# A change to a kernel

A Trainium2 kernel in raw Bass. Each change is traced through the code before it is run; then its result is given, and at the end why.

## The inputs

The reference program's inputs, by name, type and shape:

~~~text
x: float32 [16, 128, 256]
ctx_2048: float32 [16, 128, 256]
pos_BxS2: int32 [16, 128]
itok_BxS_4096_4607: int32 [16, 128]
L0_attn_wq: float32 [256, 256]
L0_attn_bq: float32 [256]
L0_attn_wk: float32 [256, 256]
L0_attn_bk: float32 [256]
L0_attn_wv: float32 [256, 256]
L0_attn_bv: float32 [256]
L0_attn_wo: float32 [256, 256]
L0_attn_bo: float32 [256]
L0_xattn_ssm_kernel: float32 [16, 256]
L0_xattn_D: float32 [16]
L0_ffn_gate_w: float32 [8, 256]
L0_ffn_w13: float32 [8, 512, 256]
L0_ffn_w2: float32 [8, 256, 256]
L0_ffn_sw1: float32 [256, 256]
L0_ffn_sw2: float32 [256, 256]
L0_ffn_sw3: float32 [256, 256]
L0_ffn_expert_bias: float32 [8]
L1_attn_Wq: float32 [256, 256]
L1_attn_Wk: float32 [256, 256]
L1_attn_Wv: float32 [256, 256]
L1_attn_Wo: float32 [256, 256]
L1_xattn_Wq: float32 [2048, 256]
L1_xattn_Wk: float32 [512, 256]
L1_xattn_Wv: float32 [512, 256]
L1_xattn_Wo: float32 [256, 2048]
L1_xattn_q_norm_w: float32 [128]
L1_xattn_k_norm_w: float32 [128]
L1_ffn_gate_w: float32 [16, 256]
L1_ffn_expert_gate_up: float32 [16, 352, 256]
L1_ffn_expert_down: float32 [16, 256, 176]
L1_ffn_shared_gate_up: float32 [1408, 256]
L1_ffn_shared_down: float32 [256, 704]
L1_ffn_shared_gate_vec: float32 [1, 256]
~~~

## The kernel

This version passes the check below. Parts that the changes do not touch are left out, as marked.

~~~python
from contextlib import ExitStack
import numpy as np
import concourse.bass as bass
from concourse import mybir
F32 = mybir.dt.float32
BF16 = mybir.dt.bfloat16
I32 = mybir.dt.int32
U32 = mybir.dt.uint32
ALU = mybir.AluOpType
ACT = mybir.ActivationFunctionType
AX = mybir.AxisListType
P = 128
NB = 16
D = 256
KC = D // P
NH = 16
LN_EPS = 1e-5
class Chain:
    def __init__(self, eng, sem, per, first=0):
        self.eng, self.sem, self.per, self.first = eng, sem, per, first
# ... lines 21 to 31 left out
        self.sem = ctx.enter_context(nc.semaphore(name + "_loaded"))
# ... lines 33 to 85 left out
    def sem(name):
        made.append(nc.alloc_semaphore(prefix + "_" + name))
        return made[-1]
# ... lines 89 to 97 left out
def layer_norm_stats(nc, link, r, stats, mv, ve, fence):
    link(nc.vector.bn_stats(stats[:, :], r))
    nc.vector.sem_inc(fence, 1)
    link(nc.vector.bn_aggr(mv[:, :], stats[:, :]))
    return nc.vector.tensor_scalar(ve[:, :], mv[:, 1:2], LN_EPS, None, ALU.add)
class ZeroRows:
    def __init__(self, nc, ctx, name, dram, rows, n):
        self.sem = ctx.enter_context(nc.semaphore(name + "_zeroed"))
# ... lines 106 to 110 left out
class Sorted:
# ... lines 112 to 125 left out
    def mark(self, nc, link, iota, idxf, between=None):
# ... lines 127 to 131 left out
        with nc.allow_low_precision(reason="the sums are 0 or 1"):
            link(nc.vector.tensor_reduce(self.mask[:, 4:4 + NB, :], self.oh.rearrange("p k b e -> p b e k"), AX.X, ALU.add))
# ... lines 134 to 144 left out
    def place(self, nc, link, ps_rank, ps_count, between=None):
# ... lines 146 to 149 left out
        for i, d in enumerate(self.steps):
# ... lines 151 to 158 left out
        link(nc.vector.tensor_reduce(self.slot.rearrange("p k b -> p (k b)"), self.slots.rearrange("p k b e -> p (k b) e"), AX.X, ALU.add))
        return nc.vector.tensor_copy(self.slot_u[:], self.slot[:])
    def experts(self, nc, link, number):
        E, T = self.E, self.T
        link(nc.vector.tensor_tensor(self.past[:], number[0:1, 0:T].unsqueeze(2).to_broadcast([1, T, E]),
                                     self.upto[0:1, :].unsqueeze(1).to_broadcast([1, T, E]), ALU.is_ge))
        link(nc.vector.tensor_reduce(self.expf[:], self.past[:], AX.X, ALU.add))
# ... lines 166 to 170 left out
def mx_scales(nc, link, v, amax, scale, inv):
    link(nc.vector.tensor_reduce(amax, v, AX.X, ALU.max, apply_absolute_value=True))
# ... lines 173 to 182 left out
def attention_stage(nc, g, name, w, biases, causal, to_conv, ahead, mxw=None):
    HD = D // NH
    X, ident = g["X"], g["ident"]
    with ExitStack() as ctx:
        sb = lambda n, s, dt=F32: ctx.enter_context(nc.sbuf_tensor(f"{name}_{n}", s, dt))
        sem = stage_semaphores(nc, ctx, name)
# ... lines 189 to 201 left out
        sums = [sb(f"sums{u}", [P, NH]) for u in range(2)]
# ... lines 203 to 209 left out
        stats, mv, ve, rstd = sb("stats", [P, 6]), sb("mv", [P, 2]), sb("ve", [P, 1]), sb("rstd", [P, 1])
# ... lines 211 to 223 left out
        ve_ready, rstd_ready, xn_ready, x_out = sem("ve_ready"), sem("rstd_ready"), sem("xn_ready"), sem("x_out")
        nT_done, nT_in, zeros_set = sem("nT_done"), sem("nT_in"), sem("zeros_set")
        dback, fence = sem("dve_back"), sem("fence")
        PG = NH // 4
        GROUPS = (0, 2, 1, 3)
# ... lines 229 to 238 left out
        with nc.Block() as block:
            @block.sync
            def _(sp):
                def row(b):
                    sp.wait_ge(xT_done, b)
                    sp.dma_start(xs[:], X[:, b, :]).then_inc(xs_in, 16)
# ... lines 245 to 266 left out
            def _(pe):
                pe.wait_ge(w.sem, w.total)
                pe.wait_ge(zeros_set, 1)
                def x_transposed(b):
                    pe.wait_ge(xs_in, 16 * b + 16)
                    pe.wait_ge(v_in, b)
                    for c in range(KC):
                        m = nc.tensor.transpose(ps_xv[:, 0, c * P:(c + 1) * P], xs[:, c * P:(c + 1) * P], ident[:])
                    m.then_inc(xT_done, 1)
                def project(b):
# ... lines 277 to 280 left out
                    for i, k in enumerate(("wq", "wk")):
# ... lines 282 to 304 left out
                def probs_transposed(b, i):
# ... lines 306 to 308 left out
                    for e in range(4):
                        m = nc.tensor.transpose(pT_bank[i % 2][:, e, :], prob[:, 4 * GROUPS[i] + e, :], ident[:])
# ... lines 311 to 325 left out
                def sums_transposed(b):
                    pe.wait_ge(spread_ready, b + 1)
                    for c in range(KC):
                        m = nc.tensor.transpose(ps_o[:, 1, c, :], spread[:, 8 * c:8 * c + 8, :].rearrange("p h d -> p (h d)"), ident[:])
# ... lines 330 to 338 left out
                def result_transposed(b, u):
# ... lines 340 to 342 left out
                    for c in range(KC):
                        m = nc.tensor.transpose(ps_o[:, 1, c, :], xn[u][:, c * P:(c + 1) * P], ident[:])
# ... lines 345 to 373 left out
            def _(act):
# ... lines 375 to 381 left out
                def queries(b):
                    act.wait_ge(qk_done, b + 1)
                    act.wait_ge(s_done, b)
                    for c in range(KC):
                        if biases:
                            m = nc.scalar.activation(qT[:, c, :], ps_qk[:, 0, c, :], ACT.Identity, bias=bqs[:, c:c + 1],
# ... lines 388 to 391 left out
                def exps(b, u, i):
# ... lines 393 to 395 left out
                    for e in range(4):
                        h, bank, at = 4 * GROUPS[i] + e, r + e // 2, 2 * c + e % 2
                        m = nc.scalar.activation(prob[:, h, :], ps_s[:, bank, at, :], ACT.Exp,
                                                 bias=nmax[:, bank, at:at + 1], accum_out=sums[u][:, h:h + 1])
# ... lines 400 to 438 left out
            def _(dve):
# ... lines 440 to 449 left out
                cb = Chain(dve, dback, 2)
# ... lines 451 to 475 left out
                def row_max(b):
                    dve.wait_ge(s_done, b + 1)
                    for i in range(2):
                        nc.vector.tensor_reduce(nmax[:, 2 * i:2 * i + 2], ps_s[:, 2 * i:2 * i + 2], AX.X, ALU.max,
                                                negate=True).then_inc(max_ready, 1)
                def reciprocals(b, u):
                    dve.wait_ge(p_ready, PG * b + PG)
                    dve.wait_ge(spread_ready, b)
                    nc.vector.reciprocal(rec[:], sums[u][:]).then_inc(rec_ready, 1)
# ... lines 485 to 489 left out
                def result(b, u):
                    cb.start(b)
                    dve.wait_ge(y_done, b + 1)
                    nc.vector.tensor_tensor(res[:], ps_y[:, 0, :], X[:, b, :], ALU.add).then_inc(y_read, 1)
                    dve.wait_ge(y_read, b + 1)
                    layer_norm_stats(nc, cb.link, res[:], stats, mv, ve, fence).then_inc(ve_ready, 1)
                    dve.wait_ge(rstd_ready, b + 1)
                    if to_conv:
                        dve.wait_ge(nT_done, count(b - 1))
                        nc.vector.tensor_scalar(xn[u][:], res[:], mv[:, 0:1], rstd[:, 0:1], ALU.subtract,
                                                ALU.mult).then_inc(xn_ready, 1)
                    nc.vector.tensor_scalar(X[:, b, :], res[:], mv[:, 0:1], rstd[:, 0:1], ALU.subtract,
                                            ALU.mult).then_inc(x_out, 1)
                    dve.wait_ge(x_out, b + 1)
                    cb.end()
# ... lines 505 to 537 left out
            def _(pool):
# ... lines 539 to 550 left out
                def period(k, u, has):
# ... lines 552 to 557 left out
                    if has(-1):
                        pool.wait_ge(ve_ready, k)
                        nc.gpsimd.tensor_tensor(rstd[:, 0:1], ve[:, 0:1], g["mhalf"][:, 0:1], ALU.pow).then_inc(rstd_ready, 1)
                periods(pool, period, *span)
def conv_stage(nc, g, w, th):
    H, I = 16, 8
    N = I * I * NB
    X, ident, QT, xT, gate = g["X"], g["ident"], g["QT"], g["xT"], w["gate"]
    with ExitStack() as ctx:
        sb = lambda n, s, dt=F32: ctx.enter_context(nc.sbuf_tensor(f"conv_{n}", s, dt))
        sem = stage_semaphores(nc, ctx, "conv")
# ... lines 569 to 574 left out
        res, mv, ve, rstd = ([sb(f"{n}{u}", shape) for u in range(2)] for n, shape in (
            ("res", [P, D]), ("mv", [P, 2]), ("ve", [P, 1]), ("rstd", [P, 1])))
        stats = sb("stats", [P, 6])
# ... lines 578 to 585 left out
        ve_ready, rstd_ready, x_out, chain = sem("ve_ready"), sem("rstd_ready"), sem("x_out"), sem("dve_steps")
        fence = sem("fence")
        rT_done, xT_in, l_done = sem("rT_done"), sem("xT_in"), sem("l_done")
        with nc.Block() as block:
            @block.gpsimd
            def _(pool):
# ... lines 592 to 602 left out
                def row(b, u):
                    pool.wait_ge(ve_ready, b + 1)
                    pool.wait_ge(x_out, count(b - 1))
                    nc.gpsimd.tensor_tensor(rstd[u][:, 0:1], ve[u][:, 0:1], g["mhalf"][:, 0:1], ALU.pow).then_inc(rstd_ready, 1)
                rounds2(pool, row, nothing)
            @block.tensor
            def _(pe):
# ... lines 610 to 624 left out
                def row(b, u):
                    pe.wait_ge(res_in, count(b - 1))
                    for c in range(KC):
                        m = nc.tensor.transpose(yT[u][:, c * P:(c + 1) * P], outT[:, c, b, :], ident[:])
                    m.then_inc(oT_done, 1)
                def route(b, u):
                    pe.wait_ge(x_out, b + 1)
                    pe.wait_ge(xT_in, count(b - 1))
                    for c in range(KC):
                        m = nc.tensor.transpose(rT[u][:, c, :], X[:, b, c * P:(c + 1) * P], ident[:])
# ... lines 635 to 661 left out
            def _(dve):
                dve.wait_ge(w.sem, w.total)
                cr = Chain(dve, chain, 2)
                def head_pair(k):
                    for u in range(2):
# ... lines 667 to 672 left out
                        for c in range(KC):
                            dve.wait_ge(y_read, 2 * h + c + 1)
                            nc.vector.tensor_reduce(outT[:, c, :, bass.ds(h * I, I)].rearrange("p b j -> p j b"), prod[c][:],
                                                    AX.X, ALU.add).then_inc(out_ready, 1)
                each(dve, head_pair, H // 2)
                def front(b, u):
                    cr.start(b)
                    dve.wait_ge(oT_done, b + 1)
                    nc.vector.tensor_tensor(res[u][:], yT[u], X[:, b, :], ALU.add).then_inc(res_in, 1)
                    dve.wait_ge(res_in, b + 1)
                    dve.wait_ge(rstd_ready, count(b - 1))
                    layer_norm_stats(nc, cr.link, res[u][:], stats, mv[u], ve[u], fence).then_inc(ve_ready, 1)
                    cr.end()
                def back(b, u):
                    dve.wait_ge(rstd_ready, b + 1)
                    nc.vector.tensor_scalar(X[:, b, :], res[u][:], mv[u][:, 0:1], rstd[u][:, 0:1], ALU.subtract,
# ... lines 689 to 697 left out
def mx_limits(nc, link, v, amax, least, most):
    link(nc.vector.tensor_reduce(amax, v, AX.X, ALU.max, apply_absolute_value=True))
# ... lines 700 to 711 left out
def sparse_mx_stage(nc, g, w, th, q, w13q, w2q, pos_dram, cos_t, sin_t, marks_dram, zeroed, xbuf, ybuf, ahead):
    E, K, F = MXE, MXK, D
    QROWS, NPAIR = 2, NB // 2
    FIRST, DEPTH, GAP = 8, 8, 5
    T, G = 4, MXTILES // 4
    NX = QROWS * K * D // MXBL
    X, ident, ident_b = g["X"], g["ident"], g["ident_b"]
    with ExitStack() as ctx:
        sb = lambda n, s, dt=F32: ctx.enter_context(nc.sbuf_tensor(f"mx_{n}", s, dt))
        bank = [ctx.enter_context(nc.psum_tensor(f"mx_bank{i}", [P, 512], F32)) for i in (0, 1, 4, 5, 6, 7)]
        bank16 = [ctx.enter_context(nc.psum_tensor(f"mx_half{i}", [P, 8, P], BF16)) for i in range(2)]
        sem = stage_semaphores(nc, ctx, "mx")
        sw13, sw2, ebias = w["sw13"], w["sw2"], w["ebias"]
        xT = g["xT"]
        acc = xT.rearrange("p b c s -> p b (c s)")
# ... lines 727 to 747 left out
        got = [a[:, K * i:K * (i + 1), :] for a in hv + hm for i in range(T // K)]
        stats, mv, ve, rstd = sb("stats", [P, 6]), sb("mv", [P, NB, 2]), sb("ve", [P, NB]), sb("rstd", [P, NB])
        ps_rank = bank[3][:, 0:NB * E].rearrange("p (b e) -> p b e", e=E)
        ps_count = bank[2][:, 0:E]
        ps_t = bank[0][:, 0:F].rearrange("p (c s) -> p c s", c=F // P)
        ps_sy = bank[1][:, 0:D]
        ps_h = [bank[i] for i in (4, 5, 0, 1)]
        ps_x, ps_q = bank16
        ps_y = [bank[2 + u].rearrange("p (t d) -> p t d", t=2) for u in range(2)]
# ... lines 757 to 761 left out
        up_done, ssilu, sh_ready, sT_done, sT_in, sy_done, acc_ready = (
            sem("up_done"), sem("ssilu"), sem("sh_ready"), sem("sT_done"), sem("sT_in"), sem("sy_done"), sem("acc_ready"))
# ... lines 764 to 769 left out
        got_in = [sem(f"got_in{i}") for i in range(DEPTH)]
        sums, ve_ready, rstd_ready, x_out, dback, fence = (
            sem("sums"), sem("ve_ready"), sem("rstd_ready"), sem("x_out"), sem("dve_back"), sem("fence"))
# ... lines 773 to 783 left out
        with nc.Block() as block:
            @block.sync
            def _(sp):
# ... lines 787 to 799 left out
                def values(b):
                    sp.dma_start(got[b % DEPTH][:], ybuf[MXSPARE + b * P * K:MXSPARE + (b + 1) * P * K, :].rearrange(
                        "(p k) d -> p k d", k=K)).then_inc(got_in[b % DEPTH], 16)
# ... lines 803 to 805 left out
                for b in range(NB):
                    if b >= DEPTH:
                        sp.wait_ge(sums, K * (b - DEPTH + 1))
                    values(b)
            @block.tensor
            def _(pe):
# ... lines 812 to 823 left out
                def shared_transposed(r):
                    pe.wait_ge(sh_ready, r + 1)
                    for c in range(F // P):
                        m = nc.tensor.transpose(ps_t[:, c, :], sh[r % 2][:, c * P:(c + 1) * P], ident[:])
                    m.then_inc(sT_done, 1)
                def shared_down(r):
                    pe.wait_ge(sT_in, r + 1)
                    pe.wait_ge(acc_ready, r)
# ... lines 832 to 892 left out
                shared_rows(0, FIRST)
                pe.wait_ge(wt_in, WG)
                pe.wait_ge(map_ready, 1)
                pe.wait_ge(sh_ready, FIRST)
                pe.wait_ge(acc_ready, FIRST)
                all_groups()
                pe.wait_ge(h_ready, MXTILES)
                shared_rows(FIRST, NB)
            @block.scalar
            def _(act):
# ... lines 903 to 906 left out
                def tables():
                    act.wait_ge(angles_ready, 1)
                    nc.scalar.activation(cosv, cosv, ACT.Sin, bias=quarter[:, 0:1], scale=-1.0)
# ... lines 910 to 918 left out
                def weighted(i):
                    act.wait_ge(topn_ready, 1)
                    act.wait_ge(xq_ready, count(i - 1))
                    for r in range(QROWS):
                        b = QROWS * i + r
                        for k in range(K):
                            m = nc.scalar.activation(xv[i % 2][:, r, k, :], X[:, b, :], ACT.Copy, scale=topn[:, k, b:b + 1])
# ... lines 926 to 948 left out
                for i in range(NPAIR + 1):
                    if i < NPAIR:
                        weighted(i)
                    if i < FIRST:
# ... lines 953 to 956 left out
                for r in range(FIRST, NB + 1):
                    if r < NB:
                        shared_silu(r)
                    if r > FIRST:
# ... lines 961 to 963 left out
            def _(dve):
# ... lines 965 to 999 left out
                ch.link(nc.vector.tensor_reduce(top.rearrange("p k b -> p (k b)"), order.slots.rearrange("p k b e -> p (k b) e"), AX.X, ALU.add))
# ... lines 1001 to 1026 left out
                def accumulate(r):
                    dve.wait_ge(sy_done, r + 1)
                    nc.vector.tensor_tensor(acc[:, r, :], ps_sy, X[:, r, :], ALU.add).then_inc(acc_ready, 1)
# ... lines 1030 to 1057 left out
                cb = Chain(dve, dback, 2 * NB)
                def combine(b):
                    dve.wait_ge(acc_ready, b + 1)
                    dve.wait_ge(got_in[b % DEPTH], 16 * (b // DEPTH + 1))
                    for k in range(K):
                        nc.vector.tensor_tensor(acc[:, b, :], acc[:, b, :], got[b % DEPTH][:, k, :], ALU.add).then_inc(sums, 1)
                        dve.wait_ge(sums, K * b + k + 1)
                    layer_norm_stats(nc, cb.link, acc[:, b, :], stats, mv[:, b, :], ve[:, b:b + 1], fence).then_inc(ve_ready, 1)
                def normalise(b):
                    dve.wait_ge(rstd_ready, b + 1)
                    nc.vector.tensor_scalar(X[:, b, :], acc[:, b, :], mv[:, b, 0:1], rstd[:, b:b + 1], ALU.subtract,
                                            ALU.mult).then_inc(x_out, 1)
                for i in range(NPAIR):
                    shared_hidden(i)
                    quantise(i)
                    if i:
                        accumulate(i - 1)
                accumulate(FIRST - 1)
                dve.wait_ge(xq_ready, NPAIR)
# ... lines 1077 to 1079 left out
                cb.start(0)
                done = 0
                for r in range(FIRST, NB):
                    shared_hidden(r)
                    if r - FIRST + GAP < 8:
                        angles(r - FIRST + GAP)
                    if r > FIRST:
                        accumulate(r - 1)
# ... lines 1088 to 1092 left out
                accumulate(NB - 1)
# ... lines 1094 to 1097 left out
                cb.end()
                dve.wait_ge(x_out, NB)
            @block.gpsimd
            def _(pool):
# ... lines 1102 to 1124 left out
                for b in range(NB):
                    pool.wait_ge(ve_ready, b + 1)
                    nc.gpsimd.tensor_tensor(rstd[:, b:b + 1], ve[:, b:b + 1], g["mhalf"][:, 0:1], ALU.pow).then_inc(rstd_ready, 1)
# ... lines 1128 to 1152 left out
def cross_stage(nc, g, w, ctx_rows, cos_t, sin_t, ahead):
    H, KH, HD, HF = 16, 4, RHD, RHD // 2
    REP, NG, NT, NP_ = H // KH, KH, 2, H // 2
    EPS, SCALE = 1e-6, float(np.float32(1.0) / np.sqrt(np.float32(HD)))
    X, ident = g["X"], g["ident"]
    with ExitStack() as ctx:
# ... lines 1159 to 1174 left out
        mx, nb, sums, rsum = sb("mx", [P, H]), sb("nb", [P, H]), sb("sums", [P, H]), sb("rsum", [P, H])
# ... lines 1176 to 1178 left out
        stats, mv, ve, rstd = sb("stats", [P, 6]), sb("mv", [P, 2]), sb("ve", [P, 1]), sb("rstd", [P, 1])
# ... lines 1180 to 1185 left out
        sem = stage_semaphores(nc, ctx, "x")
        S = {n: sem(n) for n in (
# ... lines 1188 to 1190 left out
            "ve_ready", "rstd_ready", "x_out", "fence", "max_ready", "dve_back", "pool_front", "ns_ready", "rsum_ready")}
        with nc.Block() as block:
            @block.sync
            def _(sp):
                def row(b):
                    sp.wait_ge(S["xT_done"], b)
                    sp.dma_start(xs[:], X[:, b, :]).then_inc(S["xs_in"], 16)
# ... lines 1198 to 1204 left out
            def _(pe):
                pe.wait_ge(w.sem, w.total)
                def project(bank, x, w):
                    for kc in range(KC):
                        m = nc.tensor.matmul(F[bank].rearrange("p r d -> p (r d)"), x[:, kc, :], w[:, kc, :],
                                             start=kc == 0, stop=kc == KC - 1)
                    return m
                def keys_transposed(b, i):
                    pe.wait_ge(S["k_ready"], NT * b + i + 1)
                    for h in range(KH):
                        m = nc.tensor.transpose(F[i][:, h, :], kr[i][:, h, :], ident[:])
# ... lines 1216 to 1218 left out
                def queries_transposed(b, j):
                    pe.wait_ge(S["q_ready"], NG * b + j + 1)
                    for h in range(REP):
                        m = nc.tensor.transpose(F[QBANK[j]][:, h, :], qr[:, j, h, :], ident[:])
                    m.then_inc(S["qT_done"], 1)
                def front(b, u, i):
                    if i == 0:
                        pe.wait_ge(S["xs_in"], 16 * b + 16)
                        pe.wait_ge(S["qT_in"], NG * b)
                        for c in range(KC):
                            m = nc.tensor.transpose(F[0][:, c, :], xs[:, c * P:(c + 1) * P], ident[:])
# ... lines 1230 to 1257 left out
                def probs_transposed(b, i):
# ... lines 1259 to 1262 left out
                    for e in range(2):
                        for kt in range(NT):
                            m = nc.tensor.transpose(ps_p[:, kt, e, :], prob[i % 2][:, e, kt * P:(kt + 1) * P], ident[:])
# ... lines 1266 to 1299 left out
            def _(act):
# ... lines 1301 to 1330 left out
                def exps(b, u, i):
                    act.wait_ge(S["nb_ready"], NP_ * b + i + 1)
                    act.wait_ge(S["pT_done"], count(NP_ * b + i - 1))
                    for e in range(2):
                        h = 2 * i + e
                        m = nc.scalar.activation(prob[i % 2][:, e, :], ps_s[i % 2][:, e, :], ACT.Exp, bias=nb[:, h:h + 1],
                                                 scale=rs[u][:, h:h + 1], accum_out=sums[:, h:h + 1])
# ... lines 1338 to 1368 left out
            def _(dve):
# ... lines 1370 to 1372 left out
                cb = Chain(dve, S["dve_back"], 2)
                def own_part(bank, which, own_, ss, sq):
                    nc.vector.tensor_reduce(ss, sq, AX.X, ALU.add)
                    nc.vector.tensor_tensor(own_[:], bank[:], tabs[:, which, 0, :].unsqueeze(1).to_broadcast([P, REP, HD]), ALU.mult)
                def other_part(bank, which, other_):
                    for lo, hi in ((0, HF), (HF, 0)):
                        m = nc.vector.tensor_tensor(other_[:, :, lo:lo + HF], bank[:, :, hi:hi + HF],
# ... lines 1380 to 1420 left out
                def row_max(b, u, i):
# ... lines 1422 to 1425 left out
                    nc.vector.tensor_reduce(mx[:, hs], ps_s[i % 2][:], AX.X, ALU.max).then_inc(S["max_ready"], 1)
                    dve.wait_ge(S["max_ready"], NP_ * b + i + 1)
                    nc.vector.scalar_tensor_tensor(nb[:, hs], mx[:, hs], -1.0, rs[u][:, hs], ALU.mult, ALU.mult).then_inc(S["nb_ready"], 1)
                def normalise(b, i):
                    dve.wait_ge(S["exp_ready"], NP_ * b + i + 1)
                    nc.vector.reciprocal(rsum[:, 2 * i:2 * i + 2], sums[:, 2 * i:2 * i + 2]).then_inc(S["rsum_ready"], 1)
# ... lines 1432 to 1436 left out
                def take_output(b):
                    dve.wait_ge(S["y_done"], b + 1)
                    nc.vector.tensor_tensor(res[:], ps_y, X[:, b, :], ALU.add).then_inc(S["y_read"], 1)
                def result(b):
                    cb.start(b)
                    dve.wait_ge(S["y_read"], b + 1)
                    layer_norm_stats(nc, cb.link, res[:], stats, mv, ve, S["fence"]).then_inc(S["ve_ready"], 1)
                    cb.end()
                    dve.wait_ge(S["rstd_ready"], b + 1)
                    nc.vector.tensor_scalar(X[:, b, :], res[:], mv[:, 0:1], rstd[:, 0:1], ALU.subtract,
# ... lines 1447 to 1472 left out
            def _(pool):
# ... lines 1474 to 1478 left out
                def front(b, u, i):
                    if i == 0:
                        pool.wait_ge(S["ns_ready"], 1)
                        pool.wait_ge(S["q_mean"], b)
                        for which, (norm, tok) in enumerate(((0, 1), (1, 0), (1, 1))):
                            for k, (weights, table) in enumerate(((nw, cos_t), (ns, sin_t))):
                                m = nc.gpsimd.tensor_tensor(tabs[:, which, k, :].rearrange("p (a f) -> p a f", a=2),
                                                            weights[:, norm, :].rearrange("p (a f) -> p a f", a=2),
                                                            table[:, b, tok, :].unsqueeze(1).to_broadcast([P, 2, HF]), ALU.mult)
                        m.then_inc(S["tabs_ready"], 1)
                    if i == 1:
                        cp.start(b)
                        for t_ in range(NT):
                            pool.wait_ge(S["k_mean"], NT * b + t_ + 1)
                            pool.wait_ge(S["kT_done"], count(NT * b + t_ - 1))
                            nc.gpsimd.tensor_tensor(rk[t_][:], ssk[t_][:], g["mhalf"][:, 0:1].to_broadcast([P, KH]), ALU.pow)
                            cp.link(nc.gpsimd.tensor_tensor(kr[t_][:], own[t_][:], other[t_][:], ALU.add))
                            nc.gpsimd.tensor_tensor(kr[t_][:], kr[t_][:], bcast(rk[t_][:, :], HD), ALU.mult).then_inc(S["k_ready"], 1)
                        cp.end()
                    if i in (3, 4, 5, 6):
                        add_queries(b, i - 3)
                    if i == 6:
                        pool.wait_ge(S["q_mean"], b + 1)
                        pool.wait_ge(S["rs_ready"], b)
                        nc.gpsimd.tensor_tensor(rq[:], ssq[:], g["mhalf"][:, 0:1].to_broadcast([P, H]), ALU.pow).then_inc(S["rq_ready"], 1)
                def deviation(b):
                    pool.wait_ge(S["ve_ready"], b + 1)
                    nc.gpsimd.tensor_tensor(rstd[:, 0:1], ve[:, 0:1], g["mhalf"][:, 0:1], ALU.pow).then_inc(S["rstd_ready"], 1)
                def slot(b, u, i, has):
                    if i == 0 and has(-1):
                        deviation(b - 1)
                    if has(1):
                        front(b + 1, 1 - u, i)
                for i in range(NP_):
                    front(0, 0, i)
                woven(pool, slot)
                deviation(NB - 1)
RE, RK = 16, 4
FI = 176
FH = FI // 2
SE = 704 // FI
TILES = (NB * P * RK + RE * (P - 1)) // P
XW = D + 2
SPARE = TILES * P
# ... lines 1523 to 1530 stand in the diff
        sb = lambda n, s, dt=F32: ctx.enter_context(nc.sbuf_tensor(f"m_{n}", s, dt))
        bank = [ctx.enter_context(nc.psum_tensor(f"m_bank{i}", [P, 512], F32)) for i in range(8)]
        sem = stage_semaphores(nc, ctx, "m")
        gw, wsg, wsd, weg, wed = w_sh["gate"], w_sh["gu"], w_sh["down"], w_ex["gu"], w_ex["down"]
        xT = g["xT"]
        acc = xT.rearrange("p b c s -> p b (c s)")
        lg, mx, th, sig = sb("lg", [P, NB, RE]), sb("mx", [P, NB]), sb("th", [P, NB]), sb("sig", [P, NB])
        pr, m8, idx, idxf = sb("pr", [P, NB, RE]), sb("m8", [P, NB, 8]), sb("idx", [P, NB, 8], U32), sb("idxf", [P, NB, 8])
        tops, tags = sb("tops", [P, NB]), sb("tags", [P, RK, NB, 2])
        order = Sorted(sb, RE, RK, TILES)
        expert, slot_u = order.expert, order.slot_u
        sls, hs, hTs = [sb(f"sls{u}", [P, FI]) for u in range(2)], [sb(f"hs{u}", [P, HID]) for u in range(2)], sb("hTs", [P, NCH, P])
        xs = [sb(f"xs{i}", [P, XW]) for i in range(NYB)]
        xTt, sl, h, hT = ([sb(f"{n}{u}", shape) for u in range(2)] for n, shape in (
            ("xTt", [P, KC, P]), ("sl", [P, FI]), ("h", [P, FI]), ("hT", [FH, 2, P])))
        ysb, place_u = [sb(f"ysb{i}", [P, D]) for i in range(NYB)], sb("place_u", [P, TILES], U32)
        marks = sb("marks", [P, RK * NB + TILES])
        place, spare = marks[:, 0:RK * NB].rearrange("p (k b) -> p k b", k=RK), marks[:, RK * NB:]
        room = Room(weg.rearrange("p c e f -> p (c e f)"))
        got = [room.take([P, 2 * RK, D]).rearrange("p (r k) d -> p r k d", r=2) for i in range(DEPTH)]
        stats, mv, ve, rstd = sb("stats", [P, 2, 6]), sb("mv", [P, NB, 2]), sb("ve", [P, NB]), sb("rstd", [P, NB])
        ps_q = [bank[u].rearrange("p (r c s) -> p r c s", r=QROWS, c=KC) for u in range(2)]
        ps_l = bank[2][:, 0:NB * (RE + 1)].rearrange("p (b e) -> p b e", e=RE + 1)
        ps_rank = bank[3][:, 0:NB * RE].rearrange("p (b e) -> p b e", e=RE)
        ps_count = bank[7][:, 0:RE]
        ps_t = [bank[u].rearrange("p (i s) -> p i s", s=P) for u in range(2)]
# ... lines 1557 to 1562 stand in the diff
        up_done, ssilu, hs_ready, sT_done, sT_in, sy_done, acc_ready = (
            sem("up_done"), sem("ssilu"), sem("hs_ready"), sem("sT_done"), sem("sT_in"), sem("sy_done"), sem("acc_ready"))
        scattered = [sem(f"scattered{half}") for half in range(2)]
        marks_in, marked, place_ready = sem("marks_in"), sem("marked"), sem("place_ready")
        xs_in, y_stored = [sem(f"xs_in{i}") for i in range(NYB)], [sem(f"y_stored{i}") for i in range(NYB)]
# ... lines 1568 to 1577 stand in the diff
            hi = (TILES - 4) // 4
            for k in range(-lead, 4):
                peeled(k)
            with eng.Fori(1, hi) as j:
                for v in range(4):
                    period(j, v, lambda i: True)
            for k in range(4 * hi, TILES + lag):
                peeled(k)
        with nc.Block() as block:
            @block.sync
            def _(sp):
                sp.dma_start(marks[:], marks_dram).then_inc(marks_in, 16)
                w_ex.fetch(sp)
                for half in range(2):
                    sp.wait_ge(scattered[half], 16 * RK * NB // 2)
                def load(j, v, has):
                    k = 4 * j + v
                    if not isinstance(k, int) or k >= NYB:
                        sp.wait_ge(h_ready, k - NYB + 1)
                    sp.dma_start(xs[v][:], xbuf[bass.ds(k * P, P), :]).then_inc(xs_in[v], 16)
                def values(i):
                    sp.dma_start(got[i % DEPTH][:], ybuf[SPARE + 2 * i * P * RK:SPARE + 2 * (i + 1) * P * RK, :].rearrange(
                        "(r p k) d -> p r k d", r=2, k=RK)).then_inc(got_in[i % DEPTH], 16)
                def store(b):
                    sp.wait_ge(x_out, b + 1)
                    sp.dma_start(out[b], X[:, b, :]).then_inc(stored, 16)
                tile_periods(sp, load, 0, 0)
                for i in range(NYB):
                    sp.wait_ge(y_stored[i], 16 * ((TILES + NYB - 1 - i) // NYB))
                for i in range(NPAIR):
                    if i >= DEPTH:
                        sp.wait_ge(sums, RK * (i - DEPTH + 1))
                    values(i)
                for b in range(NB):
                    store(b)
                sp.wait_ge(stored, 16 * NB)
            @block.tensor
            def _(pe):
                pe.wait_ge(w_sh.sem, w_sh.total)
                def rows_transposed(i):
                    pe.wait_ge(qT_in, count(i - 1))
                    for r in range(QROWS):
                        for c in range(KC):
                            m = nc.tensor.transpose(ps_q[i % 2][:, r, c, :], X[:, QROWS * i + r, c * P:(c + 1) * P], ident[:])
# ... lines 1622 to 1631 left out
                def shared_up(r, e):
                    pe.wait_ge(hs_ready, count(SE * r + e - 1))
# ... lines 1634 to 1636 left out
                def shared_transposed(r, u):
                    pe.wait_ge(hs_ready, SE * r + (3 if u == 0 else SE))
                    pe.wait_ge(sT_in, count(2 * (r - 1) + u + 1))
                    for i in range(4 * u, min(4 * u + 4, NCH)):
                        n = LASTK if i == NCH - 1 else P
                        m = nc.tensor.transpose(ps_t[u][0:n, i % 4, :], hs[r % 2][:, i * P:i * P + n], ident[:])
                    m.then_inc(sT_done, 1)
                def shared_down(r, u):
                    pe.wait_ge(sT_in, 2 * r + u + 1)
                    if u == 0:
                        pe.wait_ge(acc_ready, r)
# ... lines 1648 to 1652 left out
                def shared_rows(lo, hi, after):
                    for r in range(lo, hi + 1):
                        for e in range(SE):
# ... lines 1656 to 1663 left out
                def tokens_transposed(k):
# ... lines 1665 to 1667 left out
                    for c in range(KC):
                        m = nc.tensor.transpose(ps_x[u][:, c, :], xs[k % NYB][:, c * P:(c + 1) * P], ident[:])
                    m.then_inc(xT_done, 1)
                def hidden_transposed(k):
# ... lines 1672 to 1674 left out
                    for i in range(2):
                        m = nc.tensor.transpose(ps_t[u][0:FH, i, :], h[u][:, i * FH:(i + 1) * FH], ident[:])
# ... lines 1677 to 1683 left out
                                             start=kc == 0, stop=kc == KC - 1)
                    m.then_inc(h_done, 1)
                def tile_down(k, e):
                    u = k % 2
                    pe.wait_ge(hT_in, k + 1)
                    pe.wait_ge(y_read, count(k - 1))
                    for i in range(2):
                        m = nc.tensor.matmul(ps_y[u], hT[u][:, i, :], wed[:, bass.ds(e, 1), i, :].rearrange("p a d -> p (a d)"),
                                             start=i == 0, stop=i == 1)
                    m.then_inc(y_done, 1)
                def all_tiles():
                    e = dict(enumerate(expert_numbers(nc, "moe", expert, 0, 4, RE - 1)))
                    tokens_transposed(0)
                    for k in range(TILES + 1):
                        if k + 1 < TILES:
                            tokens_transposed(k + 1)
                        if k:
                            hidden_transposed(k - 1)
                        if k < TILES:
                            tile_up(k, e[k])
                        if k % 4 == 2 and k + 2 < TILES:
                            n = min(4, TILES - k - 2)
                            e.update(zip(range(k + 2, k + 2 + n), expert_numbers(nc, "moe", expert, k + 2, n, RE - 1)))
                        if k:
                            tile_down(k - 1, e.pop(k - 1))
                rows_transposed(0)
                rows_transposed(1)
                for i in range(NPAIR):
                    logits(i)
                    if i + 2 < NPAIR:
                        rows_transposed(i + 2)
                def route_between(r, e):
                    if r == 1 and e == 0:
                        ranks()
                shared_rows(0, FIRST, route_between)
                pe.wait_ge(map_ready, 1)
                pe.wait_ge(w_ex.sem, w_ex.total)
                pe.wait_ge(acc_ready, FIRST)
# ... lines 1722 to 1727 stand in the diff
                    act.wait_ge(qT_done, i + 1)
                    nc.scalar.copy(xT[:, QROWS * i:QROWS * i + QROWS], ps_q[i % 2][:]).then_inc(qT_in, 1)
                act.wait_ge(lg_ready, 1)
                nc.scalar.activation(pr[:], lg[:], ACT.Exp)
                nc.scalar.activation(th[:].unsqueeze(2), ps_l[:, :, RE:RE + 1], ACT.Tanh, scale=0.5).then_inc(exp_ready, 1)
                def shared_silu(r, e):
                    n = SE * r + e
                    act.wait_ge(up_done, n + 1)
                    act.wait_ge(hs_ready, count(n - 1))
                    nc.scalar.activation(sls[e % 2][:], ps_h[e % 2][:, 0:FI], ACT.Silu).then_inc(ssilu, 1)
                def shared_in(r, u):
                    act.wait_ge(sT_done, 2 * r + u + 1)
                    act.wait_ge(sy_done, r)
                    if u == 0:
                        m = nc.scalar.copy(hTs[:, 0:4, :], ps_t[0][:])
                    else:
                        nc.scalar.copy(hTs[:, 4, :], ps_t[1][:, 0, :])
                        m = nc.scalar.copy(hTs[0:LASTK, 5, :], ps_t[1][0:LASTK, 1, :])
                    m.then_inc(sT_in, 1)
                def normalise(i):
                    for b in (2 * i, 2 * i + 1):
                        act.wait_ge(rstd_ready, b + 1)
                        nc.scalar.activation(minus[:, b:b + 1], mv[:, b, 0:1], ACT.Copy, scale=-1.0).then_inc(shifted, 1)
# ... lines 1751 to 1757 stand in the diff
                        for e in range(SE):
                            if r < hi:
                                shared_silu(r, e)
                            if r > lo and e < 2:
                                shared_in(r - 1, e)
                            if back and e == 2 and r > lo + 1:
                                normalise(r - lo - 2)
                def tile_period(j, v, has):
                    k, u = 4 * j + v, v % 2
                    if has(1):
                        act.wait_ge(xT_done, k + 2)
                        if has(-1):
                            act.wait_ge(h_done, k)
                        nc.scalar.copy(xTt[1 - u][:], ps_x[1 - u][:]).then_inc(xT_in, 1)
                    if has(-1):
                        act.wait_ge(hT_done, k)
                        if has(-3):
                            act.wait_ge(y_done, k - 2)
                        nc.scalar.copy(hT[1 - u][:], ps_t[1 - u][0:FH, 0:2, :]).then_inc(hT_in, 1)
                    if has(0):
                        act.wait_ge(h_done, k + 1)
                        if has(-2):
                            act.wait_ge(h_ready, k - 1)
                        nc.scalar.activation(sl[u][:], ps_h[u][:, 0:FI], ACT.Silu).then_inc(silu_ready, 1)
                shared_rows(0, FIRST)
                tile_periods(act, tile_period, 1, 1)
                shared_rows(FIRST, NB, back=True)
                for i in range(NB - FIRST - 1, NPAIR):
                    normalise(i)
            @block.vector
            def _(dve):
                def shared_hidden(r, e):
                    n = SE * r + e
                    if e == 0:
                        dve.wait_ge(sT_done, count(2 * (r - 1)))
                    dve.wait_ge(ssilu, n + 1)
                    nc.vector.tensor_tensor(hs[r % 2][:, e * FI:(e + 1) * FI], ps_h[e % 2][:, FI:2 * FI], sls[e % 2][:],
# ... lines 1795 to 1798 left out
                dve.wait_ge(l_done, NPAIR)
                ch.link(nc.vector.tensor_reduce(mx[:], ps_l[:, :, 0:RE], AX.X, ALU.max))
                nc.vector.tensor_tensor(lg[:], ps_l[:, :, 0:RE], bcast(mx[:, :], RE), ALU.subtract).then_inc(lg_ready, 1)
                dve.wait_ge(exp_ready, 1)
                ch.link(nc.vector.tensor_reduce(tops[:], pr[:], AX.X, ALU.add))
# ... lines 1804 to 1818 left out
                ch.link(nc.vector.tensor_reduce(tops[:], m8[:, :, 0:RK], AX.X, ALU.add))
                ch.link(nc.vector.reciprocal(tops[:], tops[:]))
                ch.link(nc.vector.tensor_tensor(tags[:, :, :, 1:2].rearrange("p k b o -> p b (k o)"), m8[:, :, 0:RK], bcast(tops[:, :], RK), ALU.mult))
                shared_hidden(1, 0)
                dve.wait_ge(rank_done, 1)
                order.place(nc, ch.link, ps_rank, ps_count, between=lambda i: shared_hidden(1, 1)).then_inc(slots_ready, 1)
                shared_hidden(1, 2)
                shared_hidden(1, 3)
                def accumulate(r):
                    dve.wait_ge(sy_done, r + 1)
                    nc.vector.scalar_tensor_tensor(acc[:, r, :], ps_y[0], sig[:, r:r + 1], X[:, r, :], ALU.mult,
                                                   ALU.add).then_inc(acc_ready, 1)
                def tile_period(j, v, has):
                    k, u = 4 * j + v, v % 2
                    if has(0):
                        dve.wait_ge(silu_ready, k + 1)
                        if has(-2):
                            dve.wait_ge(hT_done, k - 1)
                        nc.vector.scalar_tensor_tensor(h[u][:], ps_h[u][:, FI:2 * FI], xs[v][:, D + 1:XW], sl[u][:], ALU.mult,
                                                       ALU.mult).then_inc(h_ready, 1)
                    if has(1):
                        dve.wait_ge(xs_in[(v + 1) % NYB], 16 * (j + (v + 1) // NYB + 1))
                        nc.vector.tensor_tensor(place_u[:, bass.ds(k + 1, 1)], xs[(v + 1) % NYB][:, D:D + 1], spare[:, bass.ds(k + 1, 1)],
                                                ALU.max).then_inc(place_ready, 1)
                    if has(-1):
                        dve.wait_ge(y_done, k)
                        if has(-5):
                            dve.wait_ge(y_stored[(v - 1) % NYB], 16 * (j + (v - 1) // NYB))
                        nc.vector.tensor_copy(ysb[(v - 1) % NYB][:], ps_y[1 - u]).then_inc(y_read, 1)
                cb = Chain(dve, dback, 2 * NB)
                cb.start(0)
                def add(i, k):
                    both = acc[:, 2 * i:2 * i + 2, :]
                    if k == 0:
                        dve.wait_ge(acc_ready, 2 * i + 2)
                        dve.wait_ge(got_in[i % DEPTH], 16 * (i // DEPTH + 1))
                    else:
                        dve.wait_ge(sums, RK * i + k)
                    nc.vector.tensor_tensor(both, both, got[i % DEPTH][:, :, k, :], ALU.add).then_inc(sums, 1)
# ... lines 1858 to 1865 stand in the diff
                        shared_hidden(r, e)
                    accumulate(r - 1)
                    if r == 2:
                        order.experts(nc, ch.link, g["number"]).then_inc(map_ready, 1)
                        ch.end()
                accumulate(FIRST - 1)
                tile_periods(dve, tile_period, 1, 1)
                for r in range(FIRST, NB):
                    for e in range(SE):
                        shared_hidden(r, e)
                        if e == 0 and r > FIRST + 1:
                            accumulate(r - 2)
                        n = SE * (r - FIRST) + e - LAG
                        if n >= 0:
                            add(n // RK, n % RK)
# ... lines 1881 to 1892 stand in the diff
                pool.wait_ge(slots_ready, 1)
                pool.wait_ge(zeroed.sem, zeroed.total)
                for k in range(RK):
                    for half in range(2):
                        rows = slice(half * NB // 2, (half + 1) * NB // 2)
                        if k:
                            pool.wait_ge(scattered[half], 16 * k * NB // 2)
                        nc.gpsimd.tensor_copy(XA[:, rows, D:XW], tags[:, k, rows, :]).then_inc(marked, 1)
                        pool.wait_ge(marked, 2 * k + half + 1)
                        for b in range(NB)[rows]:
                            nc.gpsimd.indirect_dma_start(xbuf, bass.IndirectOffsetOnAxis(ap=slot_u[:, k, b:b + 1], axis=0),
                                                         XA[:, b, :], None).then_inc(scattered[half], 16)
                def deviation(b):
                    pool.wait_ge(ve_ready, b + 1)
                    nc.gpsimd.tensor_tensor(rstd[:, b:b + 1], ve[:, b:b + 1], g["mhalf"][:, 0:1], ALU.pow).then_inc(rstd_ready, 1)
                for k in range(TILES):
                    pool.wait_ge(place_ready, k + 1)
                    pool.wait_ge(y_read, k + 1)
                    nc.gpsimd.indirect_dma_start(ybuf, bass.IndirectOffsetOnAxis(ap=place_u[:, k:k + 1], axis=0),
                                                 ysb[k % NYB][:], None).then_inc(y_stored[k % NYB], 16)
                for b in range(NB):
                    deviation(b)
def build(nc, t, out):
    with ExitStack() as ctx:
        g = {}
        sb = lambda n, s, dt=F32: ctx.enter_context(nc.sbuf_tensor(n, s, dt))
        for n, s in (("XA", [P, NB, XW]), ("ident", [P, P]), ("half", [P, 2]), ("causal", [P, P]), ("mhalf", [P, 1]), ("iota", [P, NH]),
                     ("tri", [P, P]), ("number", [P, TILES]), ("zero", [P, 4 * MXW])):
            g[n] = sb(n, s)
        g["X"] = g["XA"][:, :, 0:D]
        for n in ("ident_b", "tri_b", "ones_b"):
            g[n] = sb(n, [P, P], BF16)
        g["freq_dram"] = t["c_freq"]
        started, stored = ctx.enter_context(nc.semaphore("started")), ctx.enter_context(nc.semaphore("stored"))
        mxq = sb("mxq", [P, WG, WROWS * D], BF16)
        g["xT"], th = sb("xT", [P, NB, KC, P]), sb("th", [P, NB, MXE])
        scratch = {n: nc.dram_tensor(n, (rows * P, width), dt, kind="Internal").ap() for n, rows, width, dt in (
            ("mx_in", MXTILES, MXW, BF16), ("mx_out", MXTILES + MXK * NB, D, F32), ("moe_in", TILES + 1, XW, F32), ("moe_out", TILES + RK * NB, D, F32))}
        zero_mx = ZeroRows(nc, ctx, "mx", scratch["mx_in"], g["zero"][:].bitcast(BF16), MXTILES // 8)
        zero_moe = ZeroRows(nc, ctx, "moe", scratch["moe_in"], g["zero"][:, 0:4 * XW], (TILES + 1) // 4)
        with ExitStack() as part:
# ... lines 1934 to 1946 left out
            g["QT"] = part.enter_context(nc.sbuf_tensor("QT", [P, KC, NB, P], F32))
            with nc.Block() as block:
                @block.sync
                def _(sp):
                    sp.dma_start(taps[:], t["kern"]).then_inc(taps_in, 16)
                    sp.dma_start(d_tap[:], t["D"]).then_inc(taps_in, 16)
                    sp.dma_start(g["X"][:], t["x"].rearrange("b s d -> s b d")).then_inc(started, 16)
                    for n in ("ident", "half", "causal", "mhalf", "iota", "tri", "number"):
# ... lines 1955 to 1962 left out
                def _(dve):
# ... lines 1964 to 1969 left out
                    nc.vector.tensor_copy(g["ident_b"][:], g["ident"][:]).then_inc(stored, 1)
# ... lines 1971 to 1985 left out
        with ExitStack() as outer:
            room = Room(mxq.rearrange("p g k -> p (g k)").bitcast(F32))
            w_sh = Loads(nc, outer, "w_sh", {
                "gate": ([P, KC, RE + 1], t["L1_ffn_gate"]),
                "gu": ([P, KC, SE, 2 * FI], t["L1_ffn_shared_gu"]), "down": ([P, -(-SE * FI // P), D], t["L1_ffn_shared_down"])},
# ... lines 1991 to 2005 left out
def kernel(**inputs):
# ... lines 2007 to 2034 left out
    h["L1_ffn_shared_gu"] = a["L1_ffn_shared_gate_up"].reshape(2, SE, FI, KC, P).transpose(4, 3, 1, 0, 2).reshape(P, KC, SE, 2 * FI)
# ... lines 2036 to 2047 left out
    h["c_marks"] = np.concatenate([SPARE + RK * token + k for k in range(RK)] + [np.arange(TILES)[None, :] * P + p[:, None]],
# ... lines 2049 to 2062 left out
~~~

## The check

Each version is built for the chip and then run in the instruction-level simulator with its race detector on. The run must end, and the outputs must be finite and agree with the reference within bounds. A version can fail by a data race, a semaphore race, a deadlock, NaN or inf, wrong values, a read of memory that it has not written, or a refusal by the build. The simulator fills memory that was never written with NaN and refuses most reads of bytes that still belong to an earlier tile.

## Change 1, to the kernel above

~~~diff
--- before.py
+++ after.py
@@ -1523,8 +1523,9 @@
 def sparse_moe_stage(nc, g, w_sh, w_ex, marks_dram, zeroed, xbuf, ybuf, out):
     HID = SE * FI
     NCH, LASTK = -(-HID // P), HID % P
-    FIRST = 13
+    FIRST = 12
     QROWS, NPAIR = 2, NB // 2
+    SPLIT = NPAIR // 2
     DEPTH, NYB, LAG = 5, 4, 3
     X, XA, ident = g["X"], g["XA"], g["ident"]
     with ExitStack() as ctx:
@@ -1557,6 +1558,7 @@
         ps_x = [bank[2 + u][:, 0:D].rearrange("p (c s) -> p c s", c=KC) for u in range(2)]
         ps_h = [bank[4 + u][:, 0:2 * FI] for u in range(2)]
         ps_y = [bank[6 + u][:, 0:D] for u in range(2)]
+        ps_sum = {SPLIT + n: bank[b].rearrange("p (r d) -> p r d", r=2) for n, b in enumerate((2, 3, 7, 4))}
         qT_done, qT_in, l_done, lg_ready, exp_ready = sem("qT_done"), sem("qT_in"), sem("l_done"), sem("lg_ready"), sem("exp_ready")
         mask_ready, rank_done, slots_ready, map_ready, steps = (
             sem("mask_ready"), sem("rank_done"), sem("slots_ready"), sem("map_ready"), sem("dve_route"))
@@ -1568,10 +1570,12 @@
         xT_done, xT_in, h_done, silu_ready, h_ready = sem("xT_done"), sem("xT_in"), sem("h_done"), sem("silu_ready"), sem("h_ready")
         hT_done, hT_in, y_done, y_read = sem("hT_done"), sem("hT_in"), sem("y_done"), sem("y_read")
         got_in = [sem(f"got_in{i}") for i in range(DEPTH)]
-        sums = sem("sums")
+        sums, bank_sums = sem("sums"), sem("bank_sums")
         shift, minus, shifted = sb("shift", [P, NB]), sb("minus", [P, NB]), sem("shifted")
         ve_ready, rstd_ready, x_out, dback, fence, stored = (
             sem("ve_ready"), sem("rstd_ready"), sem("x_out"), sem("dve_back"), sem("fence"), sem("stored"))
+        def summed(b):
+            return acc[:, b, :] if b < 2 * SPLIT else ps_sum[b // 2][:, b % 2, :]
         def tile_periods(eng, period, lead, lag):
             def peeled(k):
                 period(k // 4, k % 4, lambda i: 0 <= k + i < TILES)
@@ -1722,6 +1726,12 @@
                 all_tiles()
                 pe.wait_ge(y_read, TILES)
                 shared_rows(FIRST, NB, lambda r, e: None)
+                for i in range(SPLIT, NPAIR):
+                    pe.wait_ge(got_in[i % DEPTH], 16 * (i // DEPTH + 1))
+                    for k in range(RK):
+                        m = nc.tensor.matmul(ps_sum[i], ident[:], got[i % DEPTH][:, :, k, :], start=k == 0, stop=False)
+                    pe.wait_ge(acc_ready, 2 * i + 2)
+                    nc.tensor.matmul(ps_sum[i], ident[:], acc[:, 2 * i:2 * i + 2, :], start=False, stop=True).then_inc(bank_sums, 1)
             @block.scalar
             def _(act):
                 for i in range(NPAIR):
@@ -1751,7 +1761,7 @@
                         act.wait_ge(shifted, 2 * b + 1)
                         nc.scalar.activation(shift[:, b:b + 1], minus[:, b:b + 1], ACT.Copy, scale=rstd[:, b:b + 1]).then_inc(shifted, 1)
                         act.wait_ge(shifted, 2 * b + 2)
-                        nc.scalar.activation(X[:, b, :], acc[:, b, :], ACT.Identity, bias=shift[:, b:b + 1],
+                        nc.scalar.activation(X[:, b, :], summed(b), ACT.Identity, bias=shift[:, b:b + 1],
                                              scale=rstd[:, b:b + 1]).then_inc(x_out, 1)
                 def shared_rows(lo, hi, back=False):
                     for r in range(lo, hi + 1):
@@ -1858,8 +1868,11 @@
                 def statistics(i):
                     for u in range(2):
                         b = 2 * i + u
-                        dve.wait_ge(sums, RK * (i + 1))
-                        layer_norm_stats(nc, cb.link, acc[:, b, :], stats[:, u, :], mv[:, b, :], ve[:, b:b + 1], fence).then_inc(ve_ready, 1)
+                        if i < SPLIT:
+                            dve.wait_ge(sums, RK * (i + 1))
+                        else:
+                            dve.wait_ge(bank_sums, i - SPLIT + 1)
+                        layer_norm_stats(nc, cb.link, summed(b), stats[:, u, :], mv[:, b, :], ve[:, b:b + 1], fence).then_inc(ve_ready, 1)
                 accumulate(0)
                 for r in range(2, FIRST):
                     for e in range(SE):
@@ -1881,12 +1894,13 @@
                             if n % RK == RK - 1:
                                 statistics(n // RK)
                 accumulate(NB - 2)
-                for n in range(SE * (NB - FIRST) - LAG, RK * NPAIR):
-                    if n == RK * (NPAIR - 1):
-                        accumulate(NB - 1)
+                for n in range(SE * (NB - FIRST) - LAG, RK * SPLIT):
                     add(n // RK, n % RK)
                     if n % RK == RK - 1:
                         statistics(n // RK)
+                accumulate(NB - 1)
+                for i in range(SPLIT, NPAIR):
+                    statistics(i)
                 cb.end()
             @block.gpsimd
             def _(pool):
~~~

### Trace

1. Hunks in order.
- `FIRST` goes from 13 to 12, and `SPLIT = NPAIR // 2` = 4.
- `ps_sum` maps pairs 4, 5, 6, 7 to banks 2, 3, 7, 4, each viewed as [P, 2, 256] fp32.
- Semaphore `bank_sums` is added, and `summed(b)` selects `acc` for b < 8 and PSUM otherwise.
- TensorE gains five matmuls per pair for i = 4..7. They read `ident`, `got` and `acc`.
- ScalarE `normalise` reads `summed(b)`.
- VectorE `statistics` waits on `sums` or `bank_sums` and reads `summed(b)`.
- The VectorE tail stops its adds at n = 15, then runs `accumulate(NB - 1)` and `statistics(4..7)`.

2. `FIRST` on VectorE. Rows 0 to 11 run before the tiles, ending with `accumulate(FIRST - 1)` = row 11.
- Rows 12 to 15 give `n = SE * (r - FIRST) + e - LAG`. The first add, n = 0, is at (12, 3), and the last, n = 12, is at (15, 3).
- The tail is `range(13, 16)`, so pairs 0 to 3 get exactly 16 adds.
- `accumulate(r - 2)` runs for 12 and 13, then `accumulate(NB - 2)` for 14, then 15. Every row appears once.

3. `FIRST` on the other queues. TensorE waits `acc_ready` >= 12 before the tiles, and row 11 supplies it.
- `shared_down(13)` needs `acc_ready` 13. Row 12 is accumulated after `shared_hidden(14, 0)`, the same relative place as before. `shared_down(15)` needs 15, supplied by row 14 in the tail.
- ScalarE runs `normalise(0)`, (1), (2) at r = 14, 15, 16, then `range(3, 8)`. Each pair is normalised once.
- `statistics(0)` comes at n = 3, position (13, 2), ahead of ScalarE's (14, 2). `statistics(2)` comes at n = 11, position (15, 2), and `normalise(2)` follows `shared_in(15, 1)`. No cycle appears.

4. Are the `got` slots refilled safely? Sync waits `sums` >= 4, 8, 12 for i = 5, 6, 7.
- Pairs 0 to 3 raise `sums` to 16, so all three waits are met. Slots 0, 1, 2 were last read by VectorE adds of pairs 0, 1, 2, covered by those counts.
- Pair 4 uses slot 4, fresh. TensorE waits `got_in[4]` >= 16, then 32 on slots 0, 1, 2.
- The two loads on one slot cannot be in flight together: the second is issued only after an add that had waited for the first 16. The full multiple of 16 is what the Trainium skill's DMA page requires.

5. Does the new wait cycle close? TensorE's last pair waits `acc_ready` >= 16. VectorE reaches `accumulate(NB - 1)` after adds that need nothing from the new matmuls. `sy_done` 16 comes from `shared_rows`, issued earlier on TensorE. `statistics(4)` then waits `bank_sums` >= 1, up to 4 for pair 7. Four increments exist. No deadlock.

6. Are the matmuls legal and right? `ident[:]` is a 128 × 128 fp32 stationary operand, and the moving operand is [P, 2, 256], 512 columns.
- The output is 512 fp32, exactly one 2 KiB bank, the limit the Trainium skill's PSUM page gives.
- `start=k == 0` clears the whole bank, and the next three and the `acc` matmul accumulate. `stop=True` ends the group. The result is acc plus four values, the old sum in another order.
- `acc` rows 8 to 15 are written by `accumulate` and ordered by `acc_ready` 10, 12, 14, 16. No add rewrites them.

7. Are the four banks free when TensorE starts?
- Banks 2 and 3 held `ps_x`, whose last ScalarE copies precede the up, hidden and down steps of the final tile. `pe.wait_ge(y_read, TILES)` follows that chain.
- Bank 7 held `ps_y[1]`, whose reads are covered by the same wait. Shared down results go through `ps_y[0]`, bank 6, by `accumulate`.
- Bank 4 is `ps_h[0]`. Its last reader is `shared_hidden(15, 2)`, and `shared_transposed(15, 1)` waits `hs_ready` >= 64. That also covers the Silu, because VectorE waits `ssilu` first.

8. Do `stats`, `mv` and `ve` survive back-to-back calls? `bn_stats` and `bn_aggr` both pass through `link`, as before, and `mv` and `ve` are per row. The chain still has 2 links for each of 16 rows, matching `Chain(dve, dback, 2 * NB)`. The body of `link` is left out, but its call count is unchanged. `X[:, b, :]` is overwritten only after statistics that follow the TensorE read of `acc`, whose row had already consumed X.

9. What orders the two readers of one `ps_sum` bank? Take pair 4, rows 8 and 9, both in bank 2, all 128 partitions.
- VectorE waits `bank_sums` >= 1 and runs `bn_stats` on `ps_sum[4][:, 0, :]`. The last instruction of row 8 raises `ve_ready` to 9.
- With no wait on ScalarE, VectorE goes to u = 1. `bank_sums` >= 1 is already true, and `bn_stats` reads `ps_sum[4][:, 1, :]`.
- GpSimd meanwhile sees `ve_ready` >= 9 and raises `rstd_ready` to 9. ScalarE waits `rstd_ready` >= 9, runs two small activations through `shifted`, and reads `summed(8)` = `ps_sum[4][:, 0, :]`.

10. Is there a later edge that closes it? ScalarE's waits for row 8 are `rstd_ready` >= 9, `shifted` >= 17 and `shifted` >= 18. None depends on row 9's `bn_stats`, which would be shown only by `ve_ready` 10. In the other direction VectorE never waits on `shifted` or `x_out` inside `statistics`. The two reads are unordered.
- They touch disjoint columns, so no data value is at stake. However, the Trainium skill's PSUM page states that two engines on one bank and quadrant collide, reads against reads included, even at disjoint columns, and that colliding readers mostly get wrong data.
- The old code read `acc` in SBUF here, so the exposure is new. It repeats for pairs 5, 6, 7 in banks 3, 7, 4.

11. Would the two reads overlap in time? VectorE's row 9 read starts right behind row 8's last instruction, while ScalarE's read lies behind a GpSimd power and two activations. A likely schedule finishes the VectorE read first. The finding is a missing order rather than a certain overlap, and it depends on the check treating an unordered read pair in one bank as a conflict. Row 9's ScalarE read waits `rstd_ready` 10 and is ordered after both VectorE reads.

12. Weighing. Counts, slots, bank reuse, operands and waits all close. The one open item is the ScalarE read of the even row against the VectorE `bn_stats` of the odd row in the same PSUM bank, first met at pair 4 in bank 2. Values would come out right if the reads do not overlap, so a pass remains quite possible. The forecast is a bank conflict between unordered accesses, held with moderate confidence.

Verdict before the run: it fails with a data race (chance of passing: 44 in 100).

### Result

The version failed with a data race.

~~~text
PsumBankConflict: PSUM bank conflict (core 0): Activation READ(m_bank2) and the earlier DVE READ(m_bank2) both use PSUM bank 2, partitions 0-31, and nothing orders them: the earlier instruction is DVE instruction #2746 and engine Activation is only synchronized with DVE instructions through #2745.
Prior Instruction I-14447 : DVE BNStats wait:S[m_bank_sums]>=1 out=[dt.float32@m_stats_set+6:[[12, 128], [1, 6]]] in=[dt.float32@m_bank2_set+256:[[512, 128], [1, 256]]]  update:S[m_dve_back]++1
Current Instruction I-13842 : ACT Activation wait:S[m_shifted]>=18 out=[dt.float32@XA_set+2064:[[4128, 128], [1, 256]]] in=[dt.float32@m_bank2_set:[[512, 128], [1, 256]], dt.float32@m_shift_set+8:[[16, 128], [1, 1]], dt.float32@m_rstd_set+8:[[16, 128], [1, 1]], 0] func=ActivationFunctionType.Identity  update:S[m_x_out]++1
~~~

## Trying a fix

Steps 9 to 11 found it: DVE #2746 is row 9's `bn_stats` in bank 2, and row 8's Activation is ordered only through #2745. The repair needs `rstd_ready` >= 2 * i + 2 before either read, which covers pairs 4 to 7 without holding VectorE back.

~~~diff
--- before.py
+++ after.py
@@ -1756,6 +1756,6 @@
                     m.then_inc(sT_in, 1)
                 def normalise(i):
+                    act.wait_ge(rstd_ready, 2 * i + 2)
                     for b in (2 * i, 2 * i + 1):
-                        act.wait_ge(rstd_ready, b + 1)
                         nc.scalar.activation(minus[:, b:b + 1], mv[:, b, 0:1], ACT.Copy, scale=-1.0).then_inc(shifted, 1)
                         act.wait_ge(shifted, 2 * b + 1)
~~~

`rstd_ready` 10 follows `ve_ready` 10, which VectorE raises after row 9's `bn_stats`, so both ScalarE reads of bank 2 come later; banks 3, 7 and 4 follow likewise. `statistics` waits on neither `shifted` nor `x_out`, and `deviation` needs only `ve_ready`, so no cycle forms. The count reaches 16, enough for pair 7. What remains is a second fault in the new matmuls or bank reuse, which looks unlikely. Chance of passing: 90 in 100.

The patched version passed the check.

The run confirms that raising the wait to `rstd_ready` >= 2 * i + 2 removes the conflict; the patched version was not run on a chip. The patch cures the fault and keeps the whole change. It gives up the chance for ScalarE to work on an even row during the odd row's statistics. That order is more than needed for pairs 0 to 3, which read `acc` in SBUF, and for the two small activations.

## Why change 1 failed

The deciding rule is the message's own: two engines that use one PSUM bank and partition group need an order, even for reads of disjoint columns. The Trainium skill's PSUM page agrees that reads against reads collide. In the passing kernel both engines read `acc` in SBUF, so no bank was involved.

By the same page a chip would be harmed if the reads overlap: error status 1004 and mostly wrong read data. Whether they overlap was not run.

The trace in hindsight. The forecast was right. Steps 9 and 10 decided it, and their rows and counts recount correctly. Step 10 has one false phrase, "would be shown only by `ve_ready` 10": the message shows row 9's BNStats itself updating `m_dve_back`. ScalarE waits on neither for row 8, so the finding stands. The result settles step 11's doubt whether the check treats an unordered read pair in one bank as a conflict; its "likely schedule" stays a guess. Step 8 rests on the left-out body of `link`, and step 7 partly on left-out TensorE lines; the patched version's pass reports no fault in either.

To carry over. When a buffer read by two engines moves from SBUF to PSUM, list every pair of accesses that different engines make to one bank and 32-partition group, reads against reads and disjoint columns included. Each pair needs an order, or must be placed in different banks or different partition groups.
